# A change to a kernel

A Trainium2 kernel in Tile for eight cores. Each change is traced through the code before it is run; then its result is given, and at the end why.

## The inputs

From the reference program:

~~~python
kernel_name = 'mk_hybrid_d1_jaxref_r4_96247f'
~~~

The reference program's inputs, by name, type and shape, before any split over the cores:

~~~text
L0_attn_a_x: bfloat16 [16, 512, 256]
L0_attn_a_ln_gamma: bfloat16 [256]
L0_attn_a_ln_beta: bfloat16 [256]
L0_attn_a_Wq: bfloat16 [256, 256]
L0_attn_a_bq: bfloat16 [256]
L0_attn_a_Wk: bfloat16 [256, 256]
L0_attn_a_bk: bfloat16 [256]
L0_attn_a_Wv: bfloat16 [256, 256]
L0_attn_a_bv: bfloat16 [256]
L0_attn_a_Wo: bfloat16 [256, 256]
L0_attn_a_bo: bfloat16 [256]
L0_attn_b_Wq: bfloat16 [256, 256]
L0_attn_b_bq: bfloat16 [256]
L0_attn_b_Wk: bfloat16 [256, 256]
L0_attn_b_bk: bfloat16 [256]
L0_attn_b_Wv: bfloat16 [256, 256]
L0_attn_b_bv: bfloat16 [256]
L0_attn_b_Wo: bfloat16 [256, 256]
L0_attn_b_bo: bfloat16 [256]
L0_attn_b_pos_bias: bfloat16 [16, 1023]
L0_ffn_w_gate: bfloat16 [704, 256]
L0_ffn_w_up: bfloat16 [704, 256]
L0_ffn_w_down: bfloat16 [256, 704]
~~~

## The kernel

This version passes the check below.

~~~python
import numpy as np
import ml_dtypes
import concourse.bass as bass
import concourse.tile as tile
from concourse import mybir
F32 = mybir.dt.float32
BF = mybir.dt.bfloat16
FP16 = mybir.dt.float16
U16 = mybir.dt.uint16
AF = mybir.ActivationFunctionType
ALU = mybir.AluOpType
AX = mybir.AxisListType
PSUM = bass.MemoryType.PSUM
D = 256
L = 512
H = 16
FF = 704
NB = FF // 16
EPS = 1e-5
NEG = -1.0e9
PFX_A = "L0_attn_a_"
PFX_B = "L0_attn_b_"
STAND_BETA = 0.05
MAGIC = 1.5 * 2.0**32
def input_shard_spec():
    return {"L0_attn_a_x": (("core_a", "core_b", "hbm"), None, None)}
def _bf(a):
    return np.asarray(a, np.float32).astype(ml_dtypes.bfloat16)
def _consts():
    c = {}
    c["ident"] = _bf(np.eye(128))
    j64 = np.zeros((128, 64))
    for p in range(128):
        j64[p, 63 - p % 64] = 1.0
    c["j64"] = _bf(j64)
    neg = np.zeros((128, 2, 128))
    i64 = np.zeros((128, 64))
    for p in range(128):
        i64[p, p % 64] = 1.0
        for cc in range(2):
            neg[p, cc, : 64 * cc + p % 64] = NEG
    c["negm"] = _bf(neg.reshape(128, 256))
    c["i64"] = _bf(i64)
    dsel = np.zeros((128, 2, 4, 32))
    sel = np.zeros((128, 4, 2, 128))
    for q in range(4):
        for r in range(4):
            for cc in range(2):
                dsel[32 * r + 16, cc, q, cc * 16 + 4 * q + r] = 1.0
                sel[cc * 16 + 4 * q + r :: 32, q, cc, 32 * r : 32 * r + 16] = 1.0
    c["dsel"] = _bf(dsel.reshape(128, 256))
    c["sel"] = _bf(sel.reshape(128, 8 * 128))
    blk = np.zeros((128, 128))
    for p in range(128):
        if p % 32 < 16:
            blk[p, p // 32 * 32 + 16] = -STAND_BETA * 4.0
    c["blk"] = _bf(blk)
    c["ones"] = _bf(np.ones((128, 128)))
    inv = 1.0 / 10000.0 ** (np.arange(0, 16, 2, dtype=np.float32) / 16)
    fr = np.arange(L, dtype=np.float32)[:, None] * inv[None, :].astype(np.float32)
    m = (np.arange(128) % 16) // 2
    rope = np.concatenate([np.cos(fr).T[m], np.sin(fr).T[m]], axis=1).astype(np.float32)
    p = np.arange(128)
    masks = [(p // 16) % 4 == e for e in range(4)] + [(p // 32) % 2 == e for e in range(2)]
    masks = np.stack(masks, axis=1).astype(np.float32)
    c["rope"] = rope
    c["small"] = np.concatenate([masks, -0.5 * np.ones((128, 4), np.float32)], axis=1)
    return c
class Ctx:
    pass
def load_consts(k):
    nc, cp = k.nc, k.const
    cs = _consts()
    first = ("ident", "ones")
    later = ("i64", "negm", "j64", "dsel", "sel", "blk")
    for group, names in (("c0", first), ("c1", later)):
        arr = np.concatenate([cs[n] for n in names], axis=1)
        d = nc.inline_tensor(arr, name="cst_" + group)
        t = cp.tile(list(arr.shape), BF, name=group)
        k.loads[group] = lambda t=t, d=d: nc.scalar.dma_start(out=t[:], in_=d[:, :])
        o = 0
        for n in names:
            w = cs[n].shape[1]
            setattr(k, n, t[:, o : o + w])
            o += w
    for n in ("rope", "small"):
        d = nc.inline_tensor(cs[n], name="cst_" + n)
        t = cp.tile(list(cs[n].shape), F32, name=n)
        k.loads[n] = lambda t=t, d=d: nc.scalar.dma_start(out=t[:], in_=d[:, :])
        setattr(k, n, t)
    k.dsel = k.dsel.rearrange("p (c q m) -> p c q m", c=2, q=4)
    k.sel = k.sel.rearrange("p (q c m) -> p q c m", q=4, c=2)
    k.cosT = k.rope[:, 0:L]
    k.sinT = k.rope[:, L : 2 * L]
    k.mA = [k.small[:, e : e + 1] for e in range(4)]
    k.mB = [k.small[:, 4 + e : 5 + e] for e in range(2)]
    k.mhalf = k.small[:, 6:10]
def mm_tile(k, shape, dt, name):
    return k.pmm.tile(shape, dt, name=name, tag="mm")
def row_to_col(k, dst_ap, row_ap):
    nc = k.nc
    n = row_ap.shape[1] // 128
    ps = mm_tile(k, [128, n], F32, "r2c")
    for i in range(n):
        nc.tensor.matmul(
            ps[:, i : i + 1], lhsT=row_ap[:, i * 128 : (i + 1) * 128], rhs=k.ones[0:1, 0:1], start=True, stop=True
        )
    nc.vector.tensor_copy(dst_ap, ps[:, :])
def prep_a(k, ins):
    nc, cp, sp = k.nc, k.const, k.prep
    k.wA = {}
    for n in ("Wq", "Wk", "Wv"):
        k.wA[n] = cp.tile([128, 2, D], BF, name="wA_" + n)
    k.brow = sp.tile([1, 8, 128], BF, name="browA", tag="browA")
    k.bvA = cp.tile([1, D], BF, name="bvA")
    k.gam = cp.tile([128, D], BF, name="gam")
    k.bet = cp.tile([128, D], BF, name="bet")
    def ld_w(n):
        nc.sync.dma_start(out=k.wA[n][:], in_=ins[PFX_A + n][:, :].rearrange("(k p) o -> p k o", p=128))
    def ld_row(dst, n):
        nc.sync.dma_start(out=dst, in_=ins[PFX_A + n][:].rearrange("(a f) -> a f", a=1))
    def ld_bcast(dst, n):
        src = ins[PFX_A + n][:]
        nc.scalar.dma_start(out=dst[:], in_=bass.AP(src.tensor, src.offset, [[0, 128], [1, D]]))
    k.loads["small"]()
    ld_bcast(k.gam, "ln_gamma")
    ld_bcast(k.bet, "ln_beta")
    k.loads["c0"]()
    k.loads["rope"]()
    for i, n in enumerate(("q", "k")):
        ld_w("W" + n)
        ld_row(k.brow[:, 4 * i : 4 * i + 2, :].rearrange("a c f -> a (c f)"), "b" + n)
    ld_w("Wv")
    ld_row(k.bvA[:], "bv")
    k.loads["c1"]()
def bias_a(k):
    nc = k.nc
    for n in ("Wq", "Wk"):
        t = k.wA[n]
        r = k.const.tile([128, 2, D], BF, name="wAr_" + n)
        tv = t[:].rearrange("p k (m two) -> p k m two", two=2)
        rv = r[:].rearrange("p k (m two) -> p k m two", two=2)
        nc.scalar.mul(rv[:, :, :, 0], tv[:, :, :, 1], -1.0)
        nc.gpsimd.tensor_copy(rv[:, :, :, 1], tv[:, :, :, 0])
        k.wA[n + "r"] = r
    v = k.brow[:].rearrange("a (i j c) (m two) -> a i j (c m) two", i=2, j=2, two=2)
    nc.vector.tensor_scalar(v[:, :, 1, :, 0], v[:, :, 0, :, 1], -1.0, None, ALU.mult)
    nc.vector.tensor_copy(v[:, :, 1, :, 1], v[:, :, 0, :, 0])
    k.bA = k.const.tile([128, 8], F32, name="bA")
    row_to_col(k, k.bA[:], k.brow[:].rearrange("a c f -> a (c f)"))
def load_wo(k, ins):
    nc, cp, sp = k.nc, k.const, k.prep
    k.rawWo = wo = sp.tile([128, 4, D], BF, name="raw_Wo", tag="wopad")
    nc.gpsimd.memset(wo[:], 0.0)
    src = ins[PFX_A + "Wo"][:, :].rearrange("(c x u p d) o -> x p d c u o", c=2, x=2, u=2, p=2)
    for r in range(4):
        for c in range(2):
            nc.sync.dma_start(out=wo[32 * r : 32 * r + 16, 2 * c : 2 * c + 2, :], in_=src[r // 2, r % 2][:, c])
    k.rowboA = sp.tile([1, D], BF, name="rowboA")
    nc.sync.dma_start(out=k.rowboA[:], in_=ins[PFX_A + "bo"][:].rearrange("(a f) -> a f", a=1))
def prep_wo(k):
    nc, cp, wo = k.nc, k.const, k.rawWo
    k.woA = cp.tile([128, 4, D], BF, name="woA")
    for q in range(4):
        nc.gpsimd.tensor_copy(k.woA[:, q, :].rearrange("p (t b) -> p t b", t=16), wo[:, q, :].rearrange("p (b t) -> p t b", t=16))
    k.boA = perm_row(k, "A", k.rowboA[:])
    yield 0.0, 0.0, 2.5
def perm_row(k, tagn, row):
    out = k.const.tile([1, D], BF, name="bo" + tagn)
    k.nc.vector.tensor_copy(out[:].rearrange("a (t b) -> a t b", t=16), row.rearrange("a (b t) -> a t b", t=16))
    return out
def load_b(k, ins):
    nc, cp, sp = k.nc, k.const, k.prep
    k.rawB = {}
    for n in ("Wq", "Wk", "Wv", "Wo"):
        t = sp.tile([128, 2, D], BF, name="rawB_" + n)
        src = ins[PFX_B + n]
        if n == "Wo":
            for kk in range(2):
                nc.sync.dma_start(out=t[:, kk, :], in_=src[:, :].rearrange("(b t) f -> t b f", t=16)[8 * kk : 8 * kk + 8])
        else:
            nc.sync.dma_start(out=t[:], in_=src[:, :].rearrange("(k p) f -> p k f", p=128))
        k.rawB[n] = t
    k.rowsB = sp.tile([1, 3 * D], BF, name="rowsB")
    for i, n in enumerate(("bq", "bk", "bo")):
        nc.sync.dma_start(out=k.rowsB[:, i * D : (i + 1) * D], in_=ins[PFX_B + n][:].rearrange("(a f) -> a f", a=1))
    k.bvB = cp.tile([1, D], BF, name="bvB")
    nc.sync.dma_start(out=k.bvB[:], in_=ins[PFX_B + "bv"][:].rearrange("(a f) -> a f", a=1))
    base = ins[PFX_B + "pos_bias"][:, :]
    k.T = []
    for c in range(8):
        t = cp.tile([128, 960], BF, name=f"T{c}")
        for g in range(2):
            src = bass.AP(base.tensor, base.offset + (4 * (c // 2) + c % 2 + 2 * g) * 1023, [[1, 64], [1, 960]])
            nc.sync.dma_start(out=t[64 * g : 64 * g + 64, :], in_=src)
        k.T.append(t)
def prep_b(k):
    nc, cp, sp = k.nc, k.const, k.prep
    k.wB = {}
    rows = k.rowsB
    prow = sp.tile([1, 4 * D], BF, name="prowB")
    nc.gpsimd.memset(prow[:], 0.0)
    for n in ("Wq", "Wk", "Wv", "Wo"):
        t = k.rawB[n]
        if n == "Wo":
            tp = sp.tile([128, 2, 512], BF, name="padB_" + n, tag="wopad")
            nc.gpsimd.memset(tp[:], 0.0)
            for o in range(2):
                nc.gpsimd.tensor_copy(
                    tp[:, o, :].rearrange("p (h e) -> p h e", e=32)[:, :, 0:16], t[:, o, :].rearrange("p (h e) -> p h e", e=16)
                )
            nk = 4
        else:
            tp = sp.tile([128, 2, D], BF, name="permB_" + n, tag="perm")
            for o in range(2):
                nc.gpsimd.tensor_copy(tp[:, o, :].rearrange("p (t b) -> p t b", t=16), t[:, o, :].rearrange("p (b t) -> p t b", t=16))
            nk = 2
        pad = n in ("Wq", "Wk")
        wt = cp.tile([128, nk, 512 if pad else D], BF, name="wB_" + n)
        if pad:
            nc.gpsimd.memset(wt[:], 0.0)
        yield 0.0, 0.0, 4.0
        ps = mm_tile(k, [128, nk, D], BF, "wBt")
        for kk in range(nk):
            for o in range(2):
                nc.tensor.transpose(ps[:, kk, o * 128 : (o + 1) * 128], tp[:, o, kk * 128 : (kk + 1) * 128], k.ident)
        if pad:
            for kk in range(2):
                nc.vector.tensor_copy(
                    wt[:, kk, :].rearrange("p (h e) -> p h e", e=32)[:, :, 0:16], ps[:, kk, :].rearrange("p (h e) -> p h e", e=16)
                )
        else:
            nc.vector.tensor_copy(wt[:], ps[:])
        k.wB[n] = wt
        yield 0.4, 0.6, 1.0
    for i, n in enumerate(("bq", "bk")):
        pv = prow[:, i * 512 : (i + 1) * 512].rearrange("a (h e) -> a h e", e=32)
        nc.vector.tensor_copy(pv[:, :, 0:16], rows[:, i * D : (i + 1) * D].rearrange("a (h e) -> a h e", e=16))
        if n == "bk":
            nc.vector.memset(pv[:, :, 16:17], 1.0)
    k.bB = cp.tile([128, 8], F32, name="bB")
    yield 0.0, 0.5, 1.0
    row_to_col(k, k.bB[:], prow[:, :])
    k.boB = perm_row(k, "B", rows[:, 2 * D : 3 * D])
    yield 0.4, 0.3, 0.0
def quant_w(k, src, P, C, N, nm):
    nc, sp = k.nc, k.prep
    nb = N // 16
    v = nc.vector
    ab = sp.tile([P, C, N], BF, name="qab" + nm)
    v.tensor_scalar(ab[:].bitcast(U16), src[:].bitcast(U16), 0x7FFF, None, ALU.bitwise_and)
    sc = sp.tile([P, C, nb], F32, name="qsc" + nm)
    v.tensor_reduce(sc[:], ab[:].rearrange("p c (b t) -> p c b t", t=16), AX.X, ALU.max)
    v.tensor_scalar(sc[:], sc[:], 1.0 / 6.0, 1e-12, ALU.mult, ALU.max)
    rs = sp.tile([P, C, nb], F32, name="qrs" + nm)
    v.reciprocal(rs[:], sc[:])
    v.tensor_scalar(rs[:], rs[:], 2.0**-14, None, ALU.mult)
    v.tensor_scalar(sc[:], sc[:], 2.0**14, None, ALU.mult)
    xs = sp.tile([P, C, N], FP16, name="qxs" + nm)
    out = sp.tile([P, C, N], BF, name="qout" + nm)
    for c in range(C):
        v.tensor_tensor(
            xs[:, c, :].rearrange("p (b t) -> p b t", t=16),
            src[:, c, :].rearrange("p (b t) -> p b t", t=16),
            rs[:, c, :].unsqueeze(2).to_broadcast([P, nb, 16]),
            ALU.mult,
        )
    q = ab[:].bitcast(U16)
    v.tensor_scalar(q, xs[:].bitcast(U16), -0.25, 1.0 / 512.0, ALU.add, ALU.mult)
    v.tensor_scalar(xs[:].bitcast(U16), q, 512.0, None, ALU.mult)
    for c in range(C):
        v.tensor_tensor(
            out[:, c, :].rearrange("p (t b) -> p b t", t=16),
            xs[:, c, :].rearrange("p (b t) -> p b t", t=16),
            sc[:, c, :].unsqueeze(2).to_broadcast([P, nb, 16]),
            ALU.mult,
        )
    return out
def load_ffn(k, ins):
    nc, sp = k.nc, k.prep
    pid = nc.sync.partition_id()
    k.rawgu = sp.tile([88, 2, D], BF, name="raw_gu")
    for w, n in enumerate(("gate", "up")):
        src = ins["L0_ffn_w_" + n][:, :].rearrange("(b c tt) f -> c tt b f", c=8, tt=2)
        for tt in range(2):
            nc.sync.dma_start(out=k.rawgu[tt * 44 : (tt + 1) * 44, w, :], in_=src[bass.ds(pid, 1), tt])
    k.rawd = sp.tile([32, 1, FF], BF, name="raw_d")
    src = ins["L0_ffn_w_down"][:, :].rearrange("(b c tt) f -> c tt b f", c=8, tt=2)
    for tt in range(2):
        nc.sync.dma_start(out=k.rawd[tt * 16 : (tt + 1) * 16, 0, :], in_=src[bass.ds(pid, 1), tt])
def prep_ffn(k):
    nc, cp, sp = k.nc, k.const, k.prep
    mine = sp.tile([128, 544], BF, name="wmine")
    nc.gpsimd.memset(mine[:, 512:544], 0.0)
    qgu = quant_w(k, k.rawgu, 88, 2, D, "gu")
    yield 0.0, 3.5, 0.0
    qd = quant_w(k, k.rawd, 32, 1, FF, "d")
    yield 0.0, 3.5, 0.8
    ps = mm_tile(k, [128, 544], BF, "wt")
    for w in range(2):
        for kk in range(2):
            o = w * 176 + kk * 88
            nc.tensor.transpose(ps[:, o : o + 88], qgu[:, w, kk * 128 : (kk + 1) * 128], k.ident[0:88, 0:88])
    for c in range(6):
        n = 128 if c < 5 else 64
        nc.tensor.transpose(ps[0:n, 352 + 32 * c : 384 + 32 * c], qd[:, 0, c * 128 : c * 128 + n], k.ident[0:32, 0:32])
    nc.scalar.copy(mine[:, 0:512], ps[:, 0:512])
    nc.scalar.copy(mine[0:64, 512:544], ps[0:64, 512:544])
    yield 0.6, 0.0, 1.0
    k.wall = cp.tile([128, 8, 544], BF, name="wall")
    share_weights(k, mine)
    yield 0.0, 0.0, 0.0
def share_weights(k, mine):
    with k.tc.collective(replica_groups=[list(range(8))], shared_outs=[k.wall[:]], sems=1) as cc:
        (recv,) = cc.sems
        inc = cc.remote_dma_broadcast_einops(k.wall[:], mine[:], remote_sem=recv, repeat="R p f -> S p R f")
        cc.wait_inc(recv, inc, acquire=[k.wall[:]])
def w_gu(k, w, kk, n0):
    o = w * 176 + kk * 88
    return k.wall[:, n0 // 88 : n0 // 88 + 4, o : o + 88]
def w_down(k, c, n):
    return k.wall[0:n, :, 352 + 32 * c : 384 + 32 * c]
def ln_stats(k, tiles):
    nc = k.nc
    n = len(tiles)
    st = k.sm.tile([128, n, 6], F32, name="bnst")
    mv = k.sm.tile([128, n, 2], F32, name="bnmv")
    for i in range(n):
        nc.vector.bn_stats(st[:, i, :], tiles[i])
        nc.vector.bn_aggr(mv[:, i, :], st[:, i, :])
    ve = k.sm.tile([128, n], F32, name="bnve")
    rstd = k.sm.tile([128, n], F32, name="bnrs")
    nc.gpsimd.tensor_scalar(ve[:], mv[:, :, 1], EPS, None, ALU.add)
    nc.gpsimd.tensor_tensor(rstd[:], ve[:], k.mhalf[:, 0:n], ALU.pow)
    return mv, rstd
def transpose_in(k, src, xt, n0, eng):
    nc = k.nc
    n = src.shape[1]
    ps = mm_tile(k, [128, 2, n * 128], BF, "tin")
    for i in range(n):
        for kk in range(2):
            nc.tensor.transpose(ps[:, kk, i * 128 : (i + 1) * 128], src[:, i, kk * 128 : (kk + 1) * 128], k.ident)
    dst = xt[:, :, n0 * 128 : (n0 + n) * 128]
    if eng == "act":
        nc.scalar.copy(dst, ps[:])
    else:
        nc.vector.tensor_copy(dst, ps[:])
def proj(k, xt, w, ch, name):
    nc = k.nc
    ps = mm_tile(k, [128, L], F32, name)
    for kk in range(2):
        nc.tensor.matmul(ps[:], lhsT=w[:, kk, ch * 128 : (ch + 1) * 128], rhs=xt[:, kk, :], start=kk == 0, stop=kk == 1)
    return ps
def proj_v(k, xt, wv, bv, vp):
    nc = k.nc
    for j in range(0, 4, 2):
        ps = mm_tile(k, [128, 2, D], F32, "pv")
        for jj in range(2):
            for kk in range(2):
                nc.tensor.matmul(
                    ps[:, jj, :],
                    lhsT=xt[:, kk, (j + jj) * 128 : (j + jj + 1) * 128],
                    rhs=wv[:, kk, :],
                    start=kk == 0,
                    stop=False,
                )
            nc.tensor.matmul(ps[:, jj, :], lhsT=k.ones[0:1, 0:128], rhs=bv[:], start=False, stop=True)
        nc.vector.tensor_copy(
            vp[:, j : j + 2, :].rearrange("p j (h e) -> p j h e", e=32)[:, :, :, 0:16],
            ps[:].rearrange("p j (h e) -> p j h e", e=16),
        )
def qk_a(k, st):
    nc = k.nc
    xt = st.xt
    q = k.work.tile([128, 2, L], BF, name="qA", tag="q")
    kt = k.work.tile([128, 4, 2, L], BF, name="kA", tag="k")
    kv = [kt[:, p] for p in range(4)]
    for ch in range(2):
        for i, n in enumerate(("Wq", "Wk")):
            p0 = proj(k, xt, k.wA[n], ch, "p0")
            t1 = k.work.tile([128, L], F32, name="rt1", tag="rt1")
            nc.vector.scalar_tensor_tensor(t1[:], p0[:], k.bA[:, 4 * i + ch : 4 * i + ch + 1], k.cosT, ALU.add, ALU.mult)
            p1 = proj(k, xt, k.wA[n + "r"], ch, "p1")
            t2 = k.work.tile([128, L], F32, name="rt2", tag="rt2")
            nc.vector.scalar_tensor_tensor(t2[:], p1[:], k.bA[:, 4 * i + 2 + ch : 4 * i + 3 + ch], k.sinT, ALU.add, ALU.mult)
            if n == "Wq":
                nc.gpsimd.tensor_tensor(q[:, ch, :], t1[:], t2[:], ALU.add)
            else:
                kr = k.work.tile([128, L], BF, name="kr", tag="kr")
                nc.gpsimd.tensor_tensor(kr[:], t1[:], t2[:], ALU.add)
                for p in range(4):
                    nc.vector.tensor_scalar(kv[p][:, ch, :], kr[:], k.mA[p], None, ALU.mult)
            yield 0.9, 1.4, 0.0
    st.q, st.kv = q, kv
def qk_b(k, st):
    nc = k.nc
    xt = st.xt
    q = k.work.tile([128, 4, L], BF, name="qB", tag="q")
    kt = k.work.tile([128, 2, 4, L], BF, name="kB", tag="k")
    for c in range(4):
        p0 = mm_tile(k, [128, L], F32, "p0")
        for kk in range(2):
            nc.tensor.matmul(
                p0[:], lhsT=k.wB["Wq"][:, kk, c * 128 : (c + 1) * 128], rhs=xt[:, kk, :], start=kk == 0, stop=False, skip_group_check=True
            )
        sq = k.work.tile([128, L], BF, name="sq", tag="rt1")
        nc.scalar.activation(sq[:], p0[:], AF.Square, bias=k.bB[:, c : c + 1])
        p1 = proj(k, xt, k.wB["Wk"], c, "p1")
        kr = k.work.tile([128, L], BF, name="kr", tag="kr")
        nc.scalar.activation(kr[:], p1[:], AF.Identity, bias=k.bB[:, 4 + c : 5 + c])
        for p in range(2):
            nc.vector.tensor_scalar(kt[:, p, c, :], kr[:], k.mB[p], None, ALU.mult)
        yield 0.9, 0.0, 0.6
        nc.tensor.matmul(p0[:], lhsT=k.blk, rhs=sq[:], start=False, stop=True, skip_group_check=True)
        nc.vector.tensor_scalar(q[:, c, :], p0[:], k.bB[:, c : c + 1], 0.25, ALU.add, ALU.mult)
        yield 0.3, 0.4, 0.0
    st.q, st.kv = q, [kt[:, p] for p in range(2)]
HL = L // 2
FRONT_DVE = 4.0
def scores(k, kind, st, s, ch, jb, ih, i0, quad, p):
    nc = k.nc
    q0 = ih * HL
    if kind == "A":
        kc, qc = st.kv[2 * quad + p][:, ch], st.q[:, ch]
    else:
        kc, qc = st.kv[p][:, 2 * ch + quad], st.q[:, 2 * ch + quad]
    for c in range(2):
        for x in range(2):
            rows = slice(64 * x, 64 * x + 64)
            nc.tensor.matmul(
                s[64 * c : 64 * c + 64, x, i0:HL],
                lhsT=kc[rows, jb * 128 + 64 * c : jb * 128 + 64 * c + 64],
                rhs=qc[rows, q0 + i0 : q0 + HL],
                start=True,
                stop=kind == "A" and jb // 2 != ih,
                tile_position=(64 * x, 64 * c),
            )
    if kind == "A" and jb // 2 != ih:
        return
    for c in range(2):
        for x in range(2):
            rows = slice(64 * x, 64 * x + 64)
            if kind == "A":
                lhsT, rhs, w = k.i64[rows, :], k.negm[rows, 128 * c : 128 * c + 128], 128
            else:
                x0 = 448 - 128 * jb - 64 * c + q0
                lhsT, rhs, w = k.j64[rows, :], k.T[2 * (2 * ch + quad) + p][rows, x0 : x0 + HL], HL
            nc.tensor.matmul(
                s[64 * c : 64 * c + 64, x, i0 : i0 + w], lhsT=lhsT, rhs=rhs, start=False, stop=True, tile_position=(64 * x, 64 * c)
            )
def attention(k, kind, st, vp, ih):
    nc = k.nc
    nj = 2 * ih + 2 if kind == "A" else 4
    ob = k.work.tile([128, 4, HL], BF, name="ob", tag="ob")
    def pv(o, pt, ch, jb, i0):
        for quad in range(2):
            for r in range(4):
                h = ch * 8 + (4 * (r // 2) + 2 * quad + r % 2 if kind == "A" else 4 * quad + r)
                nc.tensor.matmul(
                    o[32 * r : 32 * r + 32, quad, i0:HL],
                    lhsT=vp[:, jb, 32 * h : 32 * h + 32],
                    rhs=pt[:, 4 * quad + r, i0:HL],
                    start=(jb == 0 and quad == 0),
                    stop=(jb == nj - 1 and quad == 1),
                    tile_position=(0, 32 * r),
                    skip_group_check=True,
                )
        if jb == nj - 1:
            nc.scalar.copy(ob[:, 2 * ch : 2 * ch + 2, :], o[:])
            if ch == 1:
                st.done[ih] = ob
    for ch in range(2):
        o = k.po.tile([128, 2, HL], F32, name="o")
        for jb in range(nj):
            i0 = max(0, jb * 128 - ih * HL) if kind == "A" else 0
            pt = k.ppool.tile([128, 8, HL], BF, name="pt")
            for quad in range(2):
                s = k.ps.tile([128, 2, 2, HL], F32, name="s")
                for p in range(2):
                    scores(k, kind, st, s[:, :, p, :], ch, jb, ih, i0, quad, p)
                nc.scalar.activation(
                    pt[:, 4 * quad : 4 * quad + 4, i0:HL],
                    s[:].rearrange("m x p f -> m (x p) f")[:, :, i0:HL],
                    AF.Exp,
                    scale=0.25 if kind == "A" else 1.0,
                )
                if quad == 0 and k.pvq:
                    k.pvq.pop(0)()
                if quad == 1:
                    k.pvq.append(lambda o=o, pt=pt, c=ch, j=jb, z=i0: pv(o, pt, c, j, z))
                yield
def safe_attention(k, kind, st, vp, ih):
    nc = k.nc
    ob = k.work.tile([128, 4, HL], BF, name="ob", tag="ob")
    scale = 0.25 if kind == "A" else 1.0
    for ch in range(2):
        o = k.po.tile([128, 2, HL], F32, name="o")
        for b in range(8):
            quad, r = b // 4, b % 4
            x, p = r // 2, r % 2
            rows = slice(64 * x, 64 * x + 64)
            if kind == "A":
                kc, qc = st.kv[2 * quad + p][:, ch], st.q[:, ch]
                h = ch * 8 + 4 * x + 2 * quad + p
            else:
                kc, qc = st.kv[p][:, 2 * ch + quad], st.q[:, 2 * ch + quad]
                h = ch * 8 + b
            for i in range(2):
                q0 = ih * HL + 128 * i
                nj = 2 * ih + i + 1 if kind == "A" else 4
                nk = 128 * nj
                s = k.ps.tile([128, 2, 2, HL], F32, name="s")[:, 0].rearrange("m p f -> m (p f)")[:, 0:nk]
                nc.tensor.matmul(
                    s, lhsT=qc[rows, q0 : q0 + 128], rhs=kc[rows, 0:nk], start=True, stop=False, tile_position=(64 * x, 0)
                )
                for kb in range(nk // 64 - 2 if kind == "A" else 0, nk // 64):
                    if kind == "A":
                        c = kb % 2
                        lhsT, rhs = k.negm[rows, 128 * c : 128 * c + 128], k.i64[rows, :]
                    else:
                        x0 = 448 - 64 * kb + q0
                        lhsT, rhs = k.T[2 * (2 * ch + quad) + p][rows, x0 : x0 + 128], k.j64[rows, :]
                    nc.tensor.matmul(
                        s[:, 64 * kb : 64 * kb + 64],
                        lhsT=lhsT,
                        rhs=rhs,
                        start=False,
                        stop=kb == nk // 64 - 1,
                        tile_position=(64 * x, 0),
                    )
                mx = k.sm.tile([128, 1], F32, name="smx")
                nc.vector.reduce_max(mx[:], s, AX.X)
                nc.vector.tensor_scalar(mx[:], mx[:], -scale, None, ALU.mult)
                pt = k.ppool.tile([128, 8, HL], BF, name="pt")
                ptf = pt[:].rearrange("p a f -> p (a f)")
                nc.scalar.activation(ptf[:, 0:nk], s, AF.Exp, scale=scale, bias=mx[:])
                tp = mm_tile(k, [128, L], BF, "spt")
                for jb in range(nj):
                    js = slice(128 * jb, 128 * jb + 128)
                    nc.tensor.transpose(tp[:, js], ptf[:, js], k.ident)
                nc.vector.tensor_copy(ptf[:, L : L + nk], tp[:, 0:nk])
                for jb in range(nj):
                    nc.tensor.matmul(
                        o[32 * r : 32 * r + 32, quad, 128 * i : 128 * i + 128],
                        lhsT=vp[:, jb, 32 * h : 32 * h + 32],
                        rhs=ptf[:, L + 128 * jb : L + 128 * jb + 128],
                        start=quad == 0 and i == 0 and jb == 0,
                        stop=quad == 1 and i == 1 and jb == nj - 1,
                        tile_position=(0, 32 * r),
                        skip_group_check=True,
                    )
        nc.scalar.copy(ob[:, 2 * ch : 2 * ch + 2, :], o[:])
    st.done[ih] = ob
def bad_count(k):
    nc = k.nc
    rd = k.rdall[:].rearrange("p a f -> p (a f)")
    cl = k.work.tile([128, 256], BF, name="rdcl", tag="rt1")
    nc.vector.tensor_scalar(cl[:], rd, 1e30, 1e-30, ALU.min, ALU.max)
    nc.vector.tensor_tensor(cl[:], cl[:], rd, ALU.not_equal)
    bad = k.sm.tile([128, 1], BF, name="bad")
    nc.vector.reduce_max(bad[:], cl[:], AX.X)
    ps = mm_tile(k, [1, 1], F32, "nbad")
    nc.tensor.matmul(ps[:], lhsT=bad[:], rhs=k.ones[:, 0:1], start=True, stop=True)
    n = k.sm.tile([1, 1], mybir.dt.int32, name="nbad")
    nc.vector.tensor_copy(n[:], ps[:])
    return nc.values_load(n[0:1, 0:1], min_val=0, max_val=128)
def flush(k):
    while k.pvq:
        k.pvq.pop(0)()
def epilogue(k, st, ih, wo, bo, res, dst, g, col):
    nc = k.nc
    while st.done[ih] is None:
        yield None
    ob = st.done[ih]
    den = mm_tile(k, [32, 128], F32, "den")
    n = 0
    for c in range(2):
        for q in range(4):
            nc.tensor.matmul(den[:], lhsT=k.dsel[:, c, q, :], rhs=ob[:, q, c * 128 : (c + 1) * 128], start=n == 0, stop=n == 7)
            n += 1
    strip = slice(32 * g, 32 * g + 32)
    rdb = k.rdall[strip, col, :]
    with nc.allow_low_precision("bf16 softmax normaliser"):
        nc.vector.reciprocal(rdb, den[:])
    yield 0.5, 0.9, 0.4
    on = k.work.tile([128, 4, HL], BF, name="on", tag="on")
    for ch in range(2):
        rb = mm_tile(k, [128, 2, HL], F32, "rb")
        for q in range(2):
            for c in range(2):
                nc.tensor.matmul(
                    rb[:, q, c * 128 : (c + 1) * 128], lhsT=k.sel[strip, 2 * ch + q, c, :], rhs=rdb, start=True, stop=True
                )
        nc.vector.tensor_tensor(on[:, 2 * ch : 2 * ch + 2, :], ob[:, 2 * ch : 2 * ch + 2, :], rb[:], ALU.mult)
    yield 0.5, 1.2, 0.3
    ps = mm_tile(k, [128, 2, D], F32, "op")
    for i in range(2):
        for q in range(4):
            nc.tensor.matmul(ps[:, i, :], lhsT=on[:, q, i * 128 : (i + 1) * 128], rhs=wo[:, q, :], start=q == 0, stop=False)
        nc.tensor.matmul(ps[:, i, :], lhsT=k.ones[0:1, 0:128], rhs=bo[:], start=False, stop=True)
    sl = slice(2 * ih, 2 * ih + 2)
    nc.vector.tensor_tensor(dst[:, sl, :], ps[:], res[:, sl, :], ALU.add)
    st.done[ih] = None
def pro_a(k, b, st, again=False):
    nc = k.nc
    xin = k.xin[b]
    g = nc.gpsimd
    sts = k.sm.tile([128, 4, 6], F32, name="bnst")
    mv = k.sm.tile([128, 4, 2], F32, name="bnmv")
    for i in range(4):
        nc.vector.bn_stats(sts[:, i, :], xin[:, i, :])
        nc.vector.bn_aggr(mv[:, i, :], sts[:, i, :])
    t = k.sm.tile([128, 4], F32, name="lt")
    r12 = k.sm.tile([128, 4], F32, name="lr12")
    g.tensor_scalar(t[:], mv[:, :, 1], 1.0 + EPS, EPS * EPS, ALU.mult, ALU.add)
    g.tensor_tensor(r12[:], t[:], k.mhalf, ALU.pow)
    xg = k.resid.tile([128, 4, D], F32, name="xgA", tag="r")
    xh = k.work.tile([128, 4, D], BF, name="xhA", tag="xh")
    for i in range(4):
        nc.vector.scalar_tensor_tensor(xg[:, i, :], xin[:, i, :], mv[:, i, 0:1], k.gam[:], ALU.subtract, ALU.mult)
    for i in range(4):
        nc.vector.scalar_tensor_tensor(xh[:, i, :], xg[:, i, :], r12[:, i : i + 1], k.bet[:], ALU.mult, ALU.add)
    yield 0.0, 5.0, 1.5
    if b == 1 or again:
        nc.gpsimd.memset(k.vp[b][:], 1.0)
    st.xt = k.work.tile([128, 2, L], BF, name="xtA", tag="xt")
    transpose_in(k, xh, st.xt, 0, "act")
    if b == 0 and not again:
        bias_a(k)
    yield 0.5, 0.0, 1.3
    yield from qk_a(k, st)
    proj_v(k, st.xt, k.wA["Wv"], k.bvA, k.vp[b])
    yield 1.0, 1.2, 0.2
    ve = k.sm.tile([128, 4], F32, name="lve")
    rstd = k.sm.tile([128, 4], F32, name="lrs")
    r1 = k.sm.tile([128, 4], F32, name="lr1")
    nm = k.sm.tile([128, 4], F32, name="lnm")
    g.tensor_scalar(ve[:], mv[:, :, 1], EPS, None, ALU.add)
    g.tensor_tensor(rstd[:], ve[:], k.mhalf, ALU.pow)
    g.tensor_scalar(r1[:], rstd[:], 1.0, None, ALU.add)
    g.tensor_tensor(nm[:], mv[:, :, 0], rstd[:], ALU.mult)
    g.tensor_scalar(nm[:], nm[:], -1.0, None, ALU.mult)
    st.res = k.resid.tile([128, 4, D], F32, name="resA", tag="r")
    for i in range(4):
        g.tensor_scalar(
            st.res[:, i, :].rearrange("p (t b) -> p t b", t=16),
            xin[:, i, :].rearrange("p (b t) -> p t b", t=16),
            r1[:, i : i + 1],
            nm[:, i : i + 1],
            ALU.mult,
            ALU.add,
        )
def ln_perm(k, x, ih, nm):
    nc = k.nc
    mv, rstd = ln_stats(k, [x[:, 2 * ih + i, :] for i in range(2)])
    xh = k.work.tile([128, 2, D], BF, name="xh" + nm, tag="xh" + nm)
    for i in range(2):
        nc.vector.tensor_scalar(xh[:, i, :], x[:, 2 * ih + i, :], mv[:, i, 0:1], rstd[:, i : i + 1], ALU.subtract, ALU.mult)
    return xh
def pro_b(k, b, st):
    while not st.x2done[0] or not hasattr(k, "boB"):
        yield None
    st.xt = k.work.tile([128, 2, L], BF, name="xtB", tag="xt")
    for ih in range(2):
        while not st.x2done[ih]:
            yield None
        xh = ln_perm(k, st.x2, ih, "B")
        yield 0.0, 1.5, 1.6
        transpose_in(k, xh, st.xt, 2 * ih, "dve")
        yield 0.25, 0.3, 0.4
    yield from qk_b(k, st)
    proj_v(k, st.xt, k.wB["Wv"], k.bvB, k.vp[b])
    yield 1.0, 1.2, 0.0
def quant_act(k, src, n, width, nm, post=1.0):
    nc = k.nc
    nb = width // 16
    qp = k.qpool
    def v4(t):
        return t.rearrange("p n (t b) -> p n t b", t=16)
    def bc(t):
        return t[:].unsqueeze(2).to_broadcast([128, n, 16, nb])
    sc = qp.tile([128, n, nb], F32, name="sc" + nm)
    nc.vector.tensor_reduce(sc[:], v4(src).rearrange("p n t b -> p n b t"), AX.X, ALU.max, apply_absolute_value=True)
    nc.vector.tensor_scalar(sc[:], sc[:], 2.0**14 / 6.0, 1e-12 * 2.0**14 / post, ALU.mult, ALU.max)
    rsb = qp.tile([128, n, nb], BF, name="rsb" + nm)
    with nc.allow_low_precision("block scale"):
        nc.vector.reciprocal(rsb[:], sc[:])
    scb = qp.tile([128, n, nb], BF, name="scb" + nm)
    nc.gpsimd.tensor_scalar(scb[:], sc[:], post, None, ALU.mult)
    xs = src.bitcast(FP16)
    nc.vector.tensor_tensor(v4(xs), v4(src), bc(rsb), ALU.mult)
    nc.vector.tensor_scalar(src.bitcast(U16), src.bitcast(U16), MAGIC, MAGIC, ALU.add, ALU.subtract)
    xq = qp.tile([128, n, width], BF, name="xq" + nm)
    nc.vector.tensor_tensor(v4(xq[:]), v4(xs), bc(scb), ALU.mult)
    return xq
def ffn_front(k, x, ih):
    return quant_act(k, ln_perm(k, x, ih, "F")[:], 2, D, "x")
def ffn_gen(k, x, ih, emit):
    xq = ffn_front(k, x, ih)
    yield 0.7, FRONT_DVE, 2.0
    yield from ffn_back(k, xq, ih, emit)
def ffn_back(k, xq, ih, emit, tail=False):
    nc = k.nc
    while not hasattr(k, "wall"):
        yield None
    xt = k.work.tile([128, 2, HL], BF, name="xtF", tag="xtf")
    transpose_in(k, xq, xt, 0, "act" if tail else "dve")
    yield 0.25, 0.0 if tail else 0.35, 0.6
    hts = []
    hq = [None, None]
    def down_in(ii):
        ps = mm_tile(k, [128, 6, 128], BF, "ht")
        for c in range(6):
            n = 128 if c < 5 else 64
            nc.tensor.transpose(ps[0:n, c, :], hq[ii][:, 0, c * 128 : c * 128 + n], k.ident)
        ht = k.work.tile([128, 6, 128], BF, name="htT", tag="ht", bufs=4)
        nc.scalar.copy(ht[:, 0:5, :], ps[:, 0:5, :])
        nc.scalar.copy(ht[0:64, 5, :], ps[0:64, 5, :])
        hts.append(ht)
    def down(ii):
        d = mm_tile(k, [128, D], F32, "dn")
        for c in range(6):
            n = 128 if c < 5 else 64
            nc.tensor.matmul(d[:], lhsT=hts[ii][0:n, c, :], rhs=w_down(k, c, n), start=c == 0, stop=c == 5)
        emit(2 * ih + ii, d)
    for ii in range(2):
        h = k.qpool.tile([128, 1, FF], BF, name="h", bufs=3)
        for n0 in range(0, FF, 352):
            if tail:
                g = k.ps.tile([128, 2, 2, HL], F32, name="s")[:, 0].rearrange("m p f -> m (p f)")[:, 0:352]
            else:
                g = mm_tile(k, [128, 352], F32, "g")[:, :]
            u = mm_tile(k, [128, 352], F32, "u")[:, :]
            for w, ps in ((0, g), (1, u)):
                for kk in range(2):
                    nc.tensor.matmul(
                        ps, lhsT=xt[:, kk, ii * 128 : (ii + 1) * 128], rhs=w_gu(k, w, kk, n0), start=kk == 0, stop=kk == 1
                    )
            if tail:
                sg = k.work.tile([128, 352], BF, name="sgt", tag="sg")
                nc.scalar.activation(sg[:], g, AF.Silu)
            else:
                th = k.work.tile([128, 352], F32, name="th", tag="th")
                nc.scalar.activation(th[:], g, AF.Tanh, scale=0.5)
                sg = k.work.tile([128, 352], F32, name="sg", tag="sg")
                nc.vector.scalar_tensor_tensor(sg[:], th[:], 1.0, g, ALU.add, ALU.mult)
            nc.vector.tensor_tensor(h[:, 0, n0 : n0 + 352], sg[:], u, ALU.mult)
            if n0 == 0:
                yield 0.65, 0.5 if tail else 0.9, 0.0
        hq[ii] = quant_act(k, h[:], 1, FF, "h", post=1.0 if tail else 0.5)
        yield 0.65, 3.2, 0.8
    for ii in range(2):
        down_in(ii)
        yield 0.4, 0.0, 0.8
    for ii in range(2):
        down(ii)
        yield 0.7, 0.35, 0.0
def run(gen):
    for _ in gen:
        pass
def chain(*gens):
    for g in gens:
        yield from g
def kernel(tc, ins, outs):
    nc = tc.nc
    k = Ctx()
    k.tc, k.nc = tc, nc
    x = ins["L0_attn_a_x"]
    with (
        tc.tile_pool(name="const", bufs=1) as k.const,
        tc.tile_pool(name="prep", bufs=1) as k.prep,
        tc.tile_pool(name="sm", bufs=3) as k.sm,
        tc.tile_pool(name="work", bufs=2) as k.work,
        tc.tile_pool(name="resid", bufs=5) as k.resid,
        tc.tile_pool(name="ppool", bufs=3) as k.ppool,
        tc.tile_pool(name="qpool", bufs=2) as k.qpool,
        tc.tile_pool(name="ps", bufs=2, space=PSUM) as k.ps,
        tc.tile_pool(name="po", bufs=1, space=PSUM) as k.po,
        tc.tile_pool(name="pmm", bufs=3, space=PSUM) as k.pmm,
    ):
        k.pvq = []
        k.loads = {}
        k.xin = []
        for b in range(2):
            k.xin.append(k.const.tile([128, 4, D], BF, name=f"xin{b}"))
        load_consts(k)
        k.vp = [k.const.tile([128, 4, 512], BF, name=f"vp{b}") for b in range(2)]
        nc.gpsimd.memset(k.vp[0][:], 1.0)
        def ld_x(b):
            nc.sync.dma_start(out=k.xin[b][:], in_=x[b].rearrange("(i p) f -> p i f", p=128))
        ld_x(0)
        prep_a(k, ins)
        ld_x(1)
        load_ffn(k, ins)
        load_wo(k, ins)
        load_b(k, ins)
        obf = k.const.tile([128, 8, D], BF, name="obf")
        st = [Ctx(), Ctx()]
        for b, s_ in enumerate(st):
            s_.b, s_.done, s_.x2done = b, [None, None], [False, False]
        k.rdall = k.const.tile([128, 2, 128], BF, name="rdall")
        def stage(s, name):
            t = k.resid.tile([128, 4, D], F32, name=name, tag="r")
            setattr(s, name, t)
            return t
        def epi_a(s, ih):
            while not hasattr(k, "boA"):
                yield None
            if ih == 0:
                stage(s, "x1")
            yield from epilogue(k, s, ih, k.woA, k.boA, s.res, s.x1, 2 * s.b + ih, 0)
        def epi_b(s, ih):
            if ih == 0 and not hasattr(s, "x3"):
                stage(s, "x3")
            yield from epilogue(k, s, ih, k.wB["Wo"], k.boB, s.x2, s.x3, 2 * s.b + ih, 1)
        def ffn1(s, ih):
            if ih == 0:
                stage(s, "x2")
            def emit(i, d):
                nc.vector.tensor_tensor(s.x2[:, i, :], d[:], s.x1[:, i, :], ALU.add)
            yield from ffn_gen(k, s.x1, ih, emit)
            s.x2done[ih] = True
        def ffn2(s, ih):
            def emit(i, d):
                nc.vector.tensor_tensor(
                    obf[:, 4 * s.b + i, :].rearrange("p (b t) -> p t b", t=16),
                    d[:].rearrange("p (t b) -> p t b", t=16),
                    s.x3[:, i, :].rearrange("p (t b) -> p t b", t=16),
                    ALU.add,
                )
            if s.b == 1 and ih == 1:
                yield from ffn_back(k, s.xq, ih, emit, True)
            else:
                yield from ffn_gen(k, s.x3, ih, emit)
        def tail_front():
            yield from epi_b(st[1], 1)
            st[1].xq = ffn_front(k, st[1].x3, 1)
        def att(kind, b, ih):
            return attention(k, kind, st[b], k.vp[b], ih)
        def rescue():
            for b in range(2):
                s = Ctx()
                s.b, s.done, s.x2done = b, [None, None], [False, False]
                if b == 1:
                    s.x3 = st[1].x3
                run(pro_a(k, b, s, True))
                for ih in range(2):
                    safe_attention(k, "A", s, k.vp[b], ih)
                    run(epi_a(s, ih))
                    run(ffn1(s, ih))
                run(pro_b(k, b, s))
                for ih in range(2):
                    safe_attention(k, "B", s, k.vp[b], ih)
                    run(epi_b(s, ih))
                    if b == 0 or ih == 0:
                        run(ffn2(s, ih))
                    else:
                        nc.vector.tensor_copy(st[1].xq[:], ffn_front(k, s.x3, ih)[:])
        def half(epi, ffn, b, ih):
            return chain(epi(st[b], ih), ffn(st[b], ih))
        fa = [[Stream(half(epi_a, ffn1, b, ih), True, 600 - 200 * ih) for ih in range(2)] for b in range(2)]
        fb = [[Stream(half(epi_b, ffn2, b, ih), True, 200 - 200 * ih) for ih in range(2)] for b in range(2)]
        fb[1][1] = Stream(tail_front(), True, 0)
        pb = [Stream(pro_b(k, b, st[b]), False, 800) for b in range(2)]
        prep = Stream(chain(prep_ffn(k), prep_wo(k)))
        prepb = Stream(prep_b(k))
        pa1 = Stream(pro_a(k, 1, st[1]))
        first = pro_a(k, 0, st[0])
        with tc.manual_schedule():
            next(first)
            next(first)
            tc.no_sync_barrier()
        with tc.manual_schedule(engines={mybir.EngineType.PE, mybir.EngineType.Pool}):
            run(first)
        with tc.manual_schedule(engines={mybir.EngineType.PE}):
            sched = Sched(
                k,
                [
                    (att("A", 0, 0), ()),
                    (att("A", 0, 1), ()),
                    (att("A", 1, 0), (pa1,)),
                    (att("A", 1, 1), ()),
                    (att("B", 0, 0), (pb[0],)),
                    (att("B", 0, 1), ()),
                    (att("B", 1, 0), (pb[1],)),
                    (att("B", 1, 1), ()),
                ],
                [pa1, prep, *fa[0], prepb, pb[0], *fa[1], pb[1], *fb[0], *fb[1]],
            )
            sched.run()
            flush(k)
            sched.finish(fb[0] + fb[1])
            bad = bad_count(k)
        with tc.If(bad > 0):
            rescue()
        gather(k, outs, obf, lambda: run(ffn2(st[1], 1)))
class Stream:
    def __init__(self, gen, limited=False, boost=0):
        self.gen, self.limited, self.boost = gen, limited, boost
        self.ready, self.done = 0.0, False
class Sched:
    MAIN_PE, MAIN_ACT = 0.65, 0.96
    def __init__(self, k, mains, streams):
        self.k, self.mains, self.streams = k, mains, streams
        self.pe = self.dve = self.act = 0.0
    def eligible(self):
        out, limited = [], 0
        for s in self.streams:
            if s.done:
                continue
            if s.limited:
                limited += 1
                if limited > 2:
                    continue
            out.append(s)
        return out
    def step(self, s):
        self.pe = max(self.pe, s.ready)
        try:
            with self.k.tc.high_priority(offset=s.boost):
                r = next(s.gen)
        except StopIteration:
            s.done = True
            return True
        if r is None:
            s.ready = self.pe + 0.5
            return False
        pe, dve, extra = r
        self.pe += pe
        if dve:
            self.dve = max(self.pe, self.dve) + dve
            s.ready = self.dve + extra
        else:
            s.ready = self.pe + extra
        return True
    def finish(self, needs):
        idle = 0
        while not all(s.done for s in needs):
            s = min(self.eligible(), key=lambda s: s.ready)
            idle = 0 if self.step(s) else idle + 1
            assert idle < 100, "streams blocked"
    def run(self):
        for main, needs in self.mains:
            self.finish(needs)
            for _ in main:
                self.pe = max(self.pe + self.MAIN_PE, self.act - self.MAIN_ACT)
                self.act = max(self.act, self.pe) + self.MAIN_ACT
                for s in self.eligible():
                    if s.ready <= self.pe:
                        self.step(s)
def gather(k, outs, obf, last):
    nc, tc = k.nc, k.tc
    o = outs[0][:, :, :].rearrange("a (i p) f -> (a i) p f", p=128).rearrange("(r i) p f -> r p i f", r=8)
    spans = ((0, 6), (6, 8))
    every = [nc.dram_tensor(f"every{n}", [128, 8, (b - a) * D], BF) for n, (a, b) in enumerate(spans)]
    def send(cc, n, sem):
        a, b = spans[n]
        mine = obf[:, a:b, :].rearrange("p i f -> p (i f)")
        return cc.remote_dma_broadcast_einops(every[n][:, :, :], mine, remote_sem=sem, repeat="R p f -> S p R f")
    def store(n):
        a, b = spans[n]
        for r in range(8):
            eng = nc.sync if r % 2 == 0 else nc.scalar
            eng.dma_start(out=o[r, :, a:b, :], in_=every[n][:, r, :].rearrange("p (i f) -> p i f", f=D))
    with tc.collective(replica_groups=[list(range(8))], shared_outs=[e[:, :, :] for e in every], sems=2) as cc:
        s0, s1 = cc.sems
        inc0 = send(cc, 0, s0)
        last()
        cc.wait_inc(s0, inc0, acquire=[every[0][:, :, :]])
        store(0)
        inc1 = send(cc, 1, s1)
        cc.wait_inc(s1, inc1, acquire=[every[1][:, :, :]])
        store(1)
~~~

## The check

Each version is built for the chip and then run in the instruction-level simulator with its race detector on. The run must end, and the outputs must be finite and agree with the reference within bounds. A version can fail by a data race, a semaphore race, a deadlock, NaN or inf, wrong values, a read of memory that it has not written, or a refusal by the build. The simulator fills memory that was never written with NaN and refuses most reads of bytes that still belong to an earlier tile. Tile gives a tile its slot at its first write; tiles of one tag take their slots in the order in which the code first writes them, while other ready work may be reordered; a deadlock over slots is found when the kernel is built. The race detector takes semaphore waits and drains, with what follows from them, as order. Queue order serves between TensorE's matmuls and transposes, except in the row-tile case below; on another engine it does not order a compute instruction's write after an earlier compute instruction's read, whatever the distance. It also counts as data races, when nothing orders them, two engines on one PSUM bank and 32-partition quadrant, reads included; two matmuls from different row tiles of one tiling mode into one bank and quadrant; and two Pool instructions in which different Q7 cores both read or both write the same 16 partitions, the cores being counted from each operand's start partition. A wait on an engine's compute instruction covers its earlier compute instructions. Most reads of SBUF or PSUM bytes last written under another tensor's name are refused, padding included.

## Change 1, to the kernel above

~~~diff
--- before.py
+++ after.py
@@ -369,12 +369,13 @@
             vp[:, j : j + 2, :].rearrange("p j (h e) -> p j h e", e=32)[:, :, :, 0:16],
             ps[:].rearrange("p j (h e) -> p j h e", e=16),
         )
-def qk_a(k, st):
+def qk_a(k, st, add):
     nc = k.nc
     xt = st.xt
     q = k.work.tile([128, 2, L], BF, name="qA", tag="q")
     kt = k.work.tile([128, 4, 2, L], BF, name="kA", tag="k")
     kv = [kt[:, p] for p in range(4)]
+    st.q, st.kv = q, kv
     for ch in range(2):
         for i, n in enumerate(("Wq", "Wk")):
             p0 = proj(k, xt, k.wA[n], ch, "p0")
@@ -384,14 +385,13 @@
             t2 = k.work.tile([128, L], F32, name="rt2", tag="rt2")
             nc.vector.scalar_tensor_tensor(t2[:], p1[:], k.bA[:, 4 * i + 2 + ch : 4 * i + 3 + ch], k.sinT, ALU.add, ALU.mult)
             if n == "Wq":
-                nc.gpsimd.tensor_tensor(q[:, ch, :], t1[:], t2[:], ALU.add)
+                add.tensor_tensor(q[:, ch, :], t1[:], t2[:], ALU.add)
             else:
                 kr = k.work.tile([128, L], BF, name="kr", tag="kr")
-                nc.gpsimd.tensor_tensor(kr[:], t1[:], t2[:], ALU.add)
+                add.tensor_tensor(kr[:], t1[:], t2[:], ALU.add)
                 for p in range(4):
                     nc.vector.tensor_scalar(kv[p][:, ch, :], kr[:], k.mA[p], None, ALU.mult)
             yield 0.9, 1.4, 0.0
-    st.q, st.kv = q, kv
 def qk_b(k, st):
     nc = k.nc
     xt = st.xt
@@ -628,9 +628,11 @@
     if b == 0 and not again:
         bias_a(k)
     yield 0.5, 0.0, 1.3
-    yield from qk_a(k, st)
+    qk = qk_a(k, st, nc.vector if b == 0 else g)
+    yield next(qk)
     proj_v(k, st.xt, k.wA["Wv"], k.bvA, k.vp[b])
     yield 1.0, 1.2, 0.2
+    yield from qk
     ve = k.sm.tile([128, 4], F32, name="lve")
     rstd = k.sm.tile([128, 4], F32, name="lrs")
     r1 = k.sm.tile([128, 4], F32, name="lr1")
@@ -865,18 +867,21 @@
         prep = Stream(chain(prep_ffn(k), prep_wo(k)))
         prepb = Stream(prep_b(k))
         pa1 = Stream(pro_a(k, 1, st[1]))
-        first = pro_a(k, 0, st[0])
+        first, a00 = pro_a(k, 0, st[0]), att("A", 0, 0)
         with tc.manual_schedule():
-            next(first)
-            next(first)
+            for _ in range(3):
+                next(first)
             tc.no_sync_barrier()
         with tc.manual_schedule(engines={mybir.EngineType.PE, mybir.EngineType.Pool}):
+            next(first)
+            next(a00)
+            next(a00)
             run(first)
         with tc.manual_schedule(engines={mybir.EngineType.PE}):
             sched = Sched(
                 k,
                 [
-                    (att("A", 0, 0), ()),
+                    (a00, ()),
                     (att("A", 0, 1), ()),
                     (att("A", 1, 0), (pa1,)),
                     (att("A", 1, 1), ()),
~~~

### Trace

1. The hunks in order.
 - `qk_a(k, st, add)`: a new engine argument; `st.q, st.kv = q, kv` moves from the end to just after the tile calls (tags "q", "k" of the work pool).
 - The rope adds go from `nc.gpsimd` to `add`; they read `t1`, `t2` (tags "rt1", "rt2") and write `q[:, ch, :]` or `kr` (tag "kr").
 - `pro_a`: `qk_a` becomes an object; one step of it is taken, then `proj_v`, then `yield from qk`.
 - `kernel`: `a00` is created early; three steps of `first` run in the full manual block; then in the PE and Pool block one more step of `first`, two of `a00`, then `run(first)`.
 - The `mains` list takes `a00` instead of a fresh `att("A", 0, 0)`.

2. The moved assignment. `q = k.work.tile([128, 2, L], ...)` and `kt = k.work.tile([128, 4, 2, L], ...)` only name tiles; a tile gets its slot at its first write. After the move, `st.q` and `st.kv` exist as Python attributes from the first step of `qk_a` on, so no attribute error can come from `a00`. Having the name says nothing about the bytes. That is kept for step 6.

3. The adds. For b = 0, `add` is `nc.vector`; `t1` and `t2` are [128, 512] float32 in SBUF, the output is bf16 in SBUF, all starting at partition 0. `tensor_tensor` with `ALU.add` on VectorE over two SBUF inputs from one quadrant is an ordinary form. The Trainium skill's VectorE page warns that inputs starting in different quadrants can hang; here both start at quadrant 0, so the warning has no object. For b = 1, `add` is `g`, which is `nc.gpsimd`, set near the top of `pro_a`. In `rescue`, b = 0 gives the vector engine again. These operands are legal.

4. The generator steps of `pro_a(k, 0, st[0])`, counted by its yields.
 - Call 1 ends at `yield 0.0, 5.0, 1.5`: statistics, `xg`, `xh`.
 - Call 2 ends at `yield 0.5, 0.0, 1.3`: `transpose_in` and `bias_a`.
 - Call 3 ends at `yield next(qk)`. How far does one `next(qk)` go? The loops are `for ch in range(2): for i, n in enumerate(("Wq", "Wk")):` and `yield 0.9, 1.4, 0.0` stands in the inner body, level with `if n == "Wq":`. So one step is one (ch, n) pair, here ch 0 with "Wq": p0, t1, p1, t2, and `add.tensor_tensor(q[:, ch, :], t1[:], t2[:], ALU.add)`.
 - Call 4 runs `proj_v` and ends at `yield 1.0, 1.2, 0.2`.
 - Call 5 enters `yield from qk` and does ch 0 with "Wk"; call 6 ch 1 "Wq"; call 7 ch 1 "Wk"; call 8 does the residual work and ends.

5. Calls against the kernel body. `for _ in range(3): next(first)` takes calls 1 to 3. In the second block `next(first)` takes call 4. Then `next(a00)` twice. Only then does `run(first)` take calls 5 to 8. When `a00` first runs, the issued part of Q and K is therefore `q[:, 0, :]` alone.

6. What does `a00` read in its first step? `attention(k, "A", st[0], k.vp[0], 0)`: `nj` = 2, ch = 0, jb = 0, i0 = 0, quad = 0, s of [128, 2, 2, 256] in float32. `scores` with p = 0 takes `kc, qc = st.kv[2 * quad + p][:, ch], st.q[:, ch]`, that is `kt[:, 0, 0]` and `q[:, 0]`. The first matmul has `lhsT=kc[rows, jb * 128 + 64 * c : jb * 128 + 64 * c + 64]`, rows 0 to 63, columns 0 to 63 of `kt[:, 0, 0]`. `rhs` is `qc[0:64, 0:256]`, which call 3 wrote.

7. Who writes `kt[:, 0, 0]` before that? The only writer is `nc.vector.tensor_scalar(kv[p][:, ch, :], kr[:], k.mA[p], None, ALU.mult)` in the `else` branch, for n = "Wk". For ch = 0 that is call 5, traced after both `next(a00)`. No earlier instruction touches this tile: it is fresh from `k.work.tile` and no memset covers it. Could another instance be meant? `st.kv` of `st[0]` was set by this same `qk_a` from this same `kt`. So the read precedes every write of the tile in the code's order.

8. Could the scheduler set it right? Dependencies come from the tile's access history in trace order; a read traced before the write gets no read-after-write edge, and the later write gets a write-after-read edge on it. Moreover the block is manual for PE, so the score matmuls stay ahead of the K projection `proj(k, xt, k.wA[n], ch, "p0")` of call 5 on TensorE. Nothing can place K first. The tile has not even a slot at the read, since its first write is in call 5.

9. The second `next(a00)`: before it reaches its yield it resumes with quad = 1 and reads `kt[:, 2, 0]` and `kt[:, 3, 0]`, equally unwritten. The first step reads `kt[:, 0, 0]` and `kt[:, 1, 0]`. At quad 1 `k.pvq.append(...)` queues PV for jb = 0; nothing pops it there, as the pop at quad 0 met an empty list.

10. The remaining places. `proj_v` writes `k.vp[0]`, whose memset is issued at the kernel's start, and uses `st.xt` from call 2; both are ready. `k.wA["Wv"]` and `k.bvA` are loaded in `prep_a`. In `mains`, `a00` resumes at jb = 1, after `run(first)` has written ch 0 and ch 1, so its later reads are sound. For b = 1, `pa1` is finished before `att("A", 1, 0)` through its needs, so the new order within `pro_a` does no harm. `rescue` runs `pro_a` whole before `safe_attention`, so it too is whole.

11. PSUM in the early part: the score tiles use pool `ps` with two buffers, one per quad, so two early steps fill both; ScalarE's Exp frees them without any help from later TensorE work. No slot cycle arises there. The one open point is how a read of a tile that has no slot is reported: as a read of unwritten memory, or as an instruction that can never be placed, with the K projection that feeds the tile's writer behind it in PE order. The printed lines do not show the reporting.

12. Weighing. The engine swap and the moved `proj_v` close. The score matmuls of `a00` at ch 0 read K before its only writer is issued, on every schedule, since PE order is fixed there. It is one "next" short: Q of ch 0 is done, K of ch 0 is not. The forecast is a read of memory never written; a build-time deadlock over the tile's slot is the second possibility.

Verdict before the run: it reads memory that it has not written, or goes out of bounds (chance of passing: 3 in 100).

### Result

The version read memory that it had not written, or went out of bounds.

~~~text
concourse.bass_interp.WorkerFailure: Worker process crashed during simulation: 1 (exit code 1), 2 (exit code 1), 3 (exit code 1), 4 (exit code 1), 5 (exit code 1), 6 (exit code 1), 7 (exit code 1), 8 (exit code 1)
Worker 1 raised RuntimeError: Attempt to read data for sbuf tensor kA_274 (id: 52) accessed memory that's uninitialized
(The other workers' errors are in this exception's `raised`, and on stderr.)
~~~

## Trying a fix

Step 7 found it, with steps 4 and 5 for the count: `kA_274` is `kt`, named "kA", read by the first `next(a00)` before call 5 writes its channel 0. Call 5 must precede `a00`; the other printed consumers run after their writers.

~~~diff
--- before.py
+++ after.py
@@ -875,4 +875,5 @@
         with tc.manual_schedule(engines={mybir.EngineType.PE, mybir.EngineType.Pool}):
             next(first)
+            next(first)
             next(a00)
             next(a00)
~~~

The added step projects K of channel 0 and masks it into all four `kv` copies, so both early `a00` steps read written bytes and get their read-after-write waits. Channel 1 still follows. Two score tiles fit the two slots of `ps`, one `pt` fits three, and Exp waits on nothing later. The remaining risk is a slot or scheduling conflict that the first fault hid, in the mixed manual block or in the shifted stream pacing; it looks small. Chance of passing: 87 in 100.

The patched version passed the check.

The run confirms that call 5, issued before both early `next(a00)`, cures the uninitialized read, and that no slot conflict stood behind it; the patched version was not run on a chip. Both early attention steps and every hunk stay. What it gives up is one step of lead: the early scores now follow the channel 0 K projection. A second `yield next(qk)` before `proj_v` in `pro_a` would be another place.

## Why change 1 failed

The deciding rule is that Tile draws its dependencies in the order in which the code issues the accesses: a read issued before the first write of its bytes cannot wait for it. Before the change, `run(first)` issued all of Q and K before attention took its first step.

A chip (not run) would be open to the same fault: the scores would use leftover SBUF bytes, and their Exp goes into `pt`, which the queued `pv` closure later consumes.

The trace in hindsight. The forecast was right. Steps 4 to 7 decided it, and the recount agrees with them, as it does with the K planes that steps 6 and 9 read. Steps 11 and 12 left open whether the fault would show as an unwritten read or as a slot deadlock; the result settles it as an uninitialized read in simulation, so the build did finish. The trace named no second fault, and the patched version passed with the vector-engine adds, the early `st.q, st.kv`, the earlier `proj_v` and both early attention steps.

To carry over. When a change starts a consumer generator between steps of its producer, count the producer's yields to see which buffers each step has written, and check every operand of the consumer's first steps against that list; an attribute that is already set says nothing about the bytes.
